# Trace order and buffer counts of the attention/MLP software pipeline in a fused hyperbolic transformer block

A Trainium2 kernel in Tile, reviewed for correctness before it was run.

## The reference

~~~python
import numpy as np
import jax
import jax.numpy as jnp
def _softmax(x, axis=-1):
    return jax.nn.softmax(x, axis=axis)
def _gelu(x):
    return jax.nn.gelu(x, approximate=True)
def _silu(x):
    return jax.nn.silu(x)
def _sigmoid(x):
    return jax.nn.sigmoid(x)
def _layernorm(x, axis=-1, eps=1e-05):
    m = jnp.mean(x, axis=axis, keepdims=True)
    v = jnp.var(x, axis=axis, keepdims=True)
    return (x - m) / jnp.sqrt(v + eps)
def _scatter_add(tgt, idx, src, axis=0):
    return tgt.at[idx].add(src)
def _segment_sum(src, seg, n):
    return jax.ops.segment_sum(src, seg, n)
kernel_name = 'mk_cond_resid_d1_seqx_r4_1c5ae6'
def setup_inputs(seed: int=0):
    np.random.seed(seed)
    _w = jnp.asarray
    def _rec_inputs():
        import jax
        import jax.numpy as jnp
        _rk = jax.random.key(seed)
        x = -5.13e-06 + 0.01765 * jax.random.normal(jax.random.fold_in(_rk, 1), (128, 64, 256), jnp.float32)
        _lenS = 64 - jax.random.randint(jax.random.fold_in(_rk, 7), (128,), 0, max(1, 64 // 4) + 1, jnp.int32)
        _lenS2 = 64 - jax.random.randint(jax.random.fold_in(_rk, 8), (128,), 0, max(1, 64 // 4) + 1, jnp.int32)
        cond_1024 = 0.0061147 + 1.02565 * jax.random.normal(jax.random.fold_in(_rk, 11), (128, 256), jnp.float32)
        return (x, cond_1024)
    x, cond_1024 = _rec_inputs()
    def _L0_cond_setup():
        import math
        import jax, jax.numpy as jnp
        import numpy as np
        EPS = 1e-07
        MAX_TANH_ARG = 1.0 - 1e-05
        def _norm(x):
            return jnp.sqrt(jnp.sum(x * x, axis=-1, keepdims=True)).clip(EPS)
        def logmap0(x):
            n = _norm(x)
            return jnp.arctanh(jnp.clip(n, EPS, MAX_TANH_ARG)) * x / n
        def expmap0(v):
            n = _norm(v)
            return jnp.tanh(n) * v / n
        def mobius_add(x, y):
            x2 = jnp.sum(x * x, -1, keepdims=True)
            y2 = jnp.sum(y * y, -1, keepdims=True)
            xy = jnp.sum(x * y, -1, keepdims=True)
            num = (1 + 2 * xy + y2) * x + (1 - x2) * y
            den = (1 + 2 * xy + x2 * y2).clip(EPS)
            return num / den
        def plin(x, w, b):
            return expmap0(logmap0(x) @ w + b)
        def layer_norm(x, eps=1e-06):
            m = x.mean(-1, keepdims=True)
            v = ((x - m) ** 2).mean(-1, keepdims=True)
            return (x - m) / jnp.sqrt(v + eps)
        def _beta(a, b):
            return math.exp(math.lgamma(a) + math.lgamma(b) - math.lgamma(a + b))
        D, H, FF = (256, 16, 1024)
        HD = D // H
        BETA_N = _beta(D / 2, 0.5)
        BETA_H = _beta(HD / 2, 0.5)
        def _to_heads(p):
            B, S, _ = p.shape
            t = logmap0(p).reshape(B, S, H, HD) * (BETA_H / BETA_N)
            return expmap0(jnp.transpose(t, (0, 2, 1, 3)))
        def _from_heads(ph):
            B, _, S, _ = ph.shape
            t = logmap0(ph) * (BETA_N / BETA_H)
            t = jnp.transpose(t, (0, 2, 1, 3)).reshape(B, S, D)
            return expmap0(t)
        key = jax.random.key(seed)
        ks = jax.random.split(key, 20)
        B, S = (4, 256)
        x = expmap0(0.02 * jax.random.normal(ks[0], (B, S, D), jnp.float32))
        t_emb = jax.random.normal(ks[1], (B, 1, D), jnp.float32)
        g = lambda k, sh: 0.02 * jax.random.normal(k, sh, jnp.float32)
        return {'x': x, 't_emb': t_emb, 'w_q': g(ks[2], (D, D)), 'b_q': jnp.zeros((D,), jnp.float32), 'w_k': g(ks[3], (D, D)), 'b_k': jnp.zeros((D,), jnp.float32), 'w_v': g(ks[4], (D, D)), 'b_v': jnp.zeros((D,), jnp.float32), 'w_o': g(ks[5], (D, D)), 'b_o': jnp.zeros((D,), jnp.float32), 'w_f1': g(ks[6], (D, FF)), 'b_f1': jnp.zeros((FF,), jnp.float32), 'w_f2': g(ks[7], (FF, D)), 'b_f2': jnp.zeros((D,), jnp.float32), 'w_ada': g(ks[8], (D, 6 * D)), 'b_ada': jnp.zeros((6 * D,), jnp.float32)}
    _L0_cond_all = _L0_cond_setup()
    _L0_cond_in = {k: v for k, v in _L0_cond_all.items() if k in ('w_q', 'b_q', 'w_k', 'b_k', 'w_v', 'b_v', 'w_o', 'b_o', 'w_f1', 'b_f1', 'w_f2', 'b_f2', 'w_ada', 'b_ada')}
    del _L0_cond_all
    return {'x': x, 'cond_1024': cond_1024, 'L0_cond_w_q': _L0_cond_in['w_q'], 'L0_cond_b_q': _L0_cond_in['b_q'], 'L0_cond_w_k': _L0_cond_in['w_k'], 'L0_cond_b_k': _L0_cond_in['b_k'], 'L0_cond_w_v': _L0_cond_in['w_v'], 'L0_cond_b_v': _L0_cond_in['b_v'], 'L0_cond_w_o': _L0_cond_in['w_o'], 'L0_cond_b_o': _L0_cond_in['b_o'], 'L0_cond_w_f1': _L0_cond_in['w_f1'], 'L0_cond_b_f1': _L0_cond_in['b_f1'], 'L0_cond_w_f2': _L0_cond_in['w_f2'], 'L0_cond_b_f2': _L0_cond_in['b_f2'], 'L0_cond_w_ada': _L0_cond_in['w_ada'], 'L0_cond_b_ada': _L0_cond_in['b_ada']}
def reference(x, cond_1024, L0_cond_w_q, L0_cond_b_q, L0_cond_w_k, L0_cond_b_k, L0_cond_w_v, L0_cond_b_v, L0_cond_w_o, L0_cond_b_o, L0_cond_w_f1, L0_cond_b_f1, L0_cond_w_f2, L0_cond_b_f2, L0_cond_w_ada, L0_cond_b_ada):
    import jax
    import jax.numpy as jnp
    def _L0_cond_ref(x, t_emb, w_q, b_q, w_k, b_k, w_v, b_v, w_o, b_o, w_f1, b_f1, w_f2, b_f2, w_ada, b_ada):
        import math
        import jax, jax.numpy as jnp
        import numpy as np
        EPS = 1e-07
        MAX_TANH_ARG = 1.0 - 1e-05
        def _norm(x):
            return jnp.sqrt(jnp.sum(x * x, axis=-1, keepdims=True)).clip(EPS)
        def logmap0(x):
            n = _norm(x)
            return jnp.arctanh(jnp.clip(n, EPS, MAX_TANH_ARG)) * x / n
        def expmap0(v):
            n = _norm(v)
            return jnp.tanh(n) * v / n
        def mobius_add(x, y):
            x2 = jnp.sum(x * x, -1, keepdims=True)
            y2 = jnp.sum(y * y, -1, keepdims=True)
            xy = jnp.sum(x * y, -1, keepdims=True)
            num = (1 + 2 * xy + y2) * x + (1 - x2) * y
            den = (1 + 2 * xy + x2 * y2).clip(EPS)
            return num / den
        def plin(x, w, b):
            return expmap0(logmap0(x) @ w + b)
        def layer_norm(x, eps=1e-06):
            m = x.mean(-1, keepdims=True)
            v = ((x - m) ** 2).mean(-1, keepdims=True)
            return (x - m) / jnp.sqrt(v + eps)
        def _beta(a, b):
            return math.exp(math.lgamma(a) + math.lgamma(b) - math.lgamma(a + b))
        D, H, FF = (256, 16, 1024)
        HD = D // H
        BETA_N = _beta(D / 2, 0.5)
        BETA_H = _beta(HD / 2, 0.5)
        def _to_heads(p):
            B, S, _ = p.shape
            t = logmap0(p).reshape(B, S, H, HD) * (BETA_H / BETA_N)
            return expmap0(jnp.transpose(t, (0, 2, 1, 3)))
        def _from_heads(ph):
            B, _, S, _ = ph.shape
            t = logmap0(ph) * (BETA_N / BETA_H)
            t = jnp.transpose(t, (0, 2, 1, 3)).reshape(B, S, D)
            return expmap0(t)
        ada = t_emb @ w_ada + b_ada
        sh_msa, sc_msa, g_msa, sh_mlp, sc_mlp, g_mlp = jnp.split(ada, 6, axis=-1)
        residual = x
        xn = layer_norm(logmap0(x))
        xm = expmap0(xn * (1 + sc_msa) + sh_msa)
        q = _to_heads(plin(xm, w_q, b_q))
        k = _to_heads(plin(xm, w_k, b_k))
        v = _to_heads(plin(xm, w_v, b_v))
        qt, kt, vt = (logmap0(q), logmap0(k), logmap0(v))
        scores = jnp.einsum('bhqd,bhkd->bhqk', qt, kt) / math.sqrt(HD)
        attn = jax.nn.softmax(scores, axis=-1)
        out_h = expmap0(jnp.einsum('bhqk,bhkd->bhqd', attn, vt))
        attn_out = plin(_from_heads(out_h), w_o, b_o)
        attn_t = g_msa * logmap0(attn_out)
        x = mobius_add(residual, expmap0(attn_t))
        residual = x
        xn = layer_norm(logmap0(x))
        xm = expmap0(xn * (1 + sc_mlp) + sh_mlp)
        ff = plin(plin(xm, w_f1, b_f1), w_f2, b_f2)
        ff_t = g_mlp * logmap0(ff)
        return mobius_add(residual, expmap0(ff_t))
    x = x + _L0_cond_ref(x, cond_1024[:, None, :], L0_cond_w_q, L0_cond_b_q, L0_cond_w_k, L0_cond_b_k, L0_cond_w_v, L0_cond_b_v, L0_cond_w_o, L0_cond_b_o, L0_cond_w_f1, L0_cond_b_f1, L0_cond_w_f2, L0_cond_b_f2, L0_cond_w_ada, L0_cond_b_ada)
    return x
~~~

## The kernel before

This version deadlocked:

~~~text
DeadlockException: Deadlock detected!
Tile x4_3179 (needed by I-3180, InstDMACopy from kernel.py::78) is waiting for a slot of tag 'x' of pool 'xp' (bufs=4); all of that tag's slots are held by x0_85, x1_164, x2_399, x3_1547.
Tile n1vv_3691 (needed by I-3692, InstTensorTensor from kernel.py::213) is waiting for a slot of tag 'n1vv' (without tag= or offset=, a tile's tag is its name) of pool 'sm' (bufs=2); all of that tag's slots are held by n1vv_1890, n1vv_585.
Tile x1_2_3072 (needed by I-3970, InstTensorTensor from kernel.py::331) is waiting for a slot of tag 'x1' of pool 'big' (bufs=2); all of that tag's slots are held by x1_0_355, x1_1_1468.
Tile ffm41_4058 (needed by I-4059, InstTensorScalarPtr from kernel.py::610) is waiting for a slot of tag 'w' of pool 'wk' (bufs=2); all of that tag's slots are held by ffm40_4000, wa16_3961.
Tile sela200_4854 (needed by I-4855, InstTensorCopy from kernel.py::321) is waiting for a slot of tag 'sel' of pool 'wk' (bufs=2); all of that tag's slots are held by sela180_4439, sela181_4442.
Tile vea24_5193 (needed by I-5194, InstMemset from kernel.py::406) is waiting for a slot of tag 've' of pool 'wk' (bufs=2); all of that tag's slots are held by vea20_4399, vea22_4800.
Tile ga18_4438 (needed by I-4441, InstMatmult from kernel.py::324) is waiting for a slot of tag 'bank' of pool 'ps' (bufs=4); all of that tag's slots are held by fm41_4041, ga16_3963, gm41_4061, wa18_4431.
[cut]
~~~

~~~python
import math
from contextlib import ExitStack
import concourse.bass as bass
import concourse.tile as tile
from concourse import mybir
from concourse.masks import make_identity
from concourse._compat import with_exitstack
F32 = mybir.dt.float32
I32 = mybir.dt.int32
AF = mybir.ActivationFunctionType
ALU = mybir.AluOpType
AX = mybir.AxisListType
MAXT = 0.9999899864196777
A = math.atanh(MAXT)
EPS = 1e-7
EPS2 = EPS * EPS
LN_EPS = 1e-6
def _beta(a, b):
    return math.exp(math.lgamma(a) + math.lgamma(b) - math.lgamma(a + b))
@with_exitstack
def kernel_body(
    ctx: ExitStack,
    tc: tile.TileContext,
    x: bass.AP,
    cond: bass.AP,
    w_q: bass.AP,
    b_q: bass.AP,
    w_k: bass.AP,
    b_k: bass.AP,
    w_v: bass.AP,
    b_v: bass.AP,
    w_o: bass.AP,
    b_o: bass.AP,
    w_f1: bass.AP,
    b_f1: bass.AP,
    w_f2: bass.AP,
    b_f2: bass.AP,
    w_ada: bass.AP,
    b_ada: bass.AP,
    out: bass.AP,
):
    nc = tc.nc
    P = 128
    B, S, D = x.shape
    H = 16
    HD = D // H
    FF = w_f1.shape[1]
    NJ = FF // P
    NT = B * S // P
    G = min(8, NT)
    NSG = NT // G
    R = _beta(HD / 2, 0.5) / _beta(D / 2, 0.5)
    assert S == 64 and D == 256 and G % 4 == 0 and NT % G == 0
    assert math.sqrt(H) / R < 1.0
    const = ctx.enter_context(tc.tile_pool(name="const", bufs=1))
    xp = ctx.enter_context(tc.tile_pool(name="xp", bufs=4))
    big = ctx.enter_context(tc.tile_pool(name="big", bufs=2))
    wk = ctx.enter_context(tc.tile_pool(name="wk", bufs=2))
    sm = ctx.enter_context(tc.tile_pool(name="sm", bufs=2))
    ps = ctx.enter_context(tc.tile_pool(name="ps", bufs=4, space=bass.MemoryType.PSUM))
    ps_sc = ctx.enter_context(tc.tile_pool(name="ps_sc", bufs=1, space=bass.MemoryType.PSUM))
    def bank(name):
        return ps.tile([P, 512], F32, tag="bank", name=name)
    ident = const.tile([P, P], F32, tag="ident", name="ident")
    make_identity(nc, ident)
    ones = const.tile([P, 1], F32, tag="ones", name="ones")
    nc.vector.memset(ones, 1.0)
    par = const.tile([P, 2], F32, tag="par", name="par")
    nc.vector.tensor_reduce(
        par, ident.rearrange("p (g e s) -> p e g s", e=2, s=HD), AX.XY, ALU.add
    )
    x_t = x.rearrange("(i a) s d -> (a s) i d", a=2)
    out_t = out.rearrange("(i a) s d -> (a s) i d", a=2)
    def load_x(sg):
        t = xp.tile([P, G, D], F32, tag="x", name=f"x{sg}")
        for h in range(2):
            n = G // 2
            nc.sync.dma_start(
                out=t[:, h * n : (h + 1) * n, :],
                in_=x_t[:, sg * G + h * n : sg * G + (h + 1) * n, :],
            )
        return t
    x_first = load_x(0)
    adaT = const.tile([P, 8, B], F32, tag="adaT", name="adaT")
    gate = const.tile([B, 2, D], F32, tag="gate", name="gate")
    cond_sb = wk.tile([B, D], F32, tag="junk_a", name="cond_sb")
    nc.sync.dma_start(out=cond_sb, in_=cond)
    wada = []
    for c in range(2):
        t = wk.tile([P, 6 * D], F32, tag="u", name=f"wada{c}")
        nc.scalar.dma_start(out=t, in_=w_ada[c * P : (c + 1) * P, :])
        wada.append(t)
    badaT = sm.tile([P, 12], F32, tag="badaT", name="badaT", bufs=1)
    nc.sync.dma_start(out=badaT, in_=b_ada.rearrange("(m p) -> p m", p=P))
    bgate = wk.tile([B, 2, D], F32, tag="w", name="bgate")
    for k, c in enumerate((2, 5)):
        nc.sync.dma_start(
            out=bgate[:, k, :], in_=b_ada[c * D : (c + 1) * D].partition_broadcast(B)
        )
    condT = sm.tile([P, 2, B], F32, tag="condT", name="condT", bufs=1)
    cps = bank("cps")
    for c in range(2):
        nc.tensor.transpose(
            cps[:, c * B : (c + 1) * B], cond_sb[:, c * P : (c + 1) * P], ident[:B, :B]
        )
    nc.vector.tensor_copy(condT.rearrange("p c b -> p (c b)"), cps[:, : 2 * B])
    for m in range(8):
        col = m if m < 4 else m + 2
        aps = bank(f"aps{m}")
        for c in range(2):
            nc.tensor.matmul(
                aps[:, :B],
                lhsT=wada[c][:, col * P : (col + 1) * P],
                rhs=condT[:, c, :],
                start=(c == 0),
                stop=(c == 1),
            )
        one = 1.0 if m % 4 >= 2 else 0.0
        nc.vector.tensor_scalar(
            adaT[:, m, :], aps[:, :B], badaT[:, col : col + 1], one, ALU.add, ALU.add
        )
    gps = bank("gps")
    for k, col in enumerate((2, 5)):
        for c in range(2):
            nc.tensor.matmul(
                gps[:B, k * D : (k + 1) * D],
                lhsT=condT[:, c, :],
                rhs=wada[c][:, col * D : (col + 1) * D],
                start=(c == 0),
                stop=(c == 1),
            )
    nc.vector.tensor_tensor(
        gate.rearrange("b k d -> b (k d)"),
        gps[:B, :],
        bgate.rearrange("b k d -> b (k d)"),
        ALU.add,
    )
    wqkv = const.tile([P, 2, 3 * D], F32, tag="wqkv", name="wqkv")
    bqkv = const.tile([P, 3 * D], F32, tag="bqkv", name="bqkv")
    for k, (w, b) in enumerate(((w_q, b_q), (w_k, b_k), (w_v, b_v))):
        nc.scalar.dma_start(
            out=wqkv[:, :, k * D : (k + 1) * D], in_=w.rearrange("(c p) f -> p c f", p=P)
        )
        nc.sync.dma_start(out=bqkv[:, k * D : (k + 1) * D], in_=b.partition_broadcast(P))
    wo = const.tile([P, 2, D], F32, tag="wo", name="wo")
    nc.scalar.dma_start(out=wo, in_=w_o.rearrange("(c p) f -> p c f", p=P))
    bo = const.tile([P, D], F32, tag="bo", name="bo")
    nc.sync.dma_start(out=bo, in_=b_o.partition_broadcast(P))
    w1 = const.tile([P, 2, FF], F32, tag="w1", name="w1")
    nc.scalar.dma_start(out=w1, in_=w_f1.rearrange("(c p) f -> p c f", p=P))
    b1 = const.tile([P, NJ], F32, tag="b1", name="b1")
    nc.sync.dma_start(out=b1, in_=b_f1.rearrange("(j p) -> p j", p=P))
    w2 = const.tile([P, NJ, D], F32, tag="w2", name="w2")
    nc.scalar.dma_start(out=w2, in_=w_f2.rearrange("(j p) f -> p j f", p=P))
    b2 = const.tile([P, D], F32, tag="b2", name="b2")
    nc.sync.dma_start(out=b2, in_=b_f2.partition_broadcast(P))
    def small(tag, shape=None, bufs=None, dtype=F32):
        return sm.tile(shape or [P, G], dtype, tag=tag, name=tag, bufs=bufs)
    def rsqrt(o, ss, tag):
        shape = list(ss.shape)
        ih = small(tag + "i", shape, bufs=1, dtype=I32)
        nc.vector.tensor_scalar(ih, ss.bitcast(I32), 1, None, ALU.logical_shift_right)
        nc.vector.tensor_scalar(o.bitcast(I32), ih, -1.0, float(0x5F3759DF), ALU.mult, ALU.add)
        hx = small(tag + "h", shape, bufs=1)
        nc.vector.tensor_scalar(hx, ss, -0.5, None, ALU.mult)
        t = small(tag + "t", shape, bufs=1)
        for _ in range(3):
            nc.vector.tensor_tensor(t, o, o, ALU.mult)
            nc.vector.tensor_tensor(t, t, hx, ALU.mult)
            nc.vector.scalar_tensor_tensor(o, t, 1.5, o, ALU.add, ALU.mult)
    def clip_factor(o, ss, tag):
        t = small(tag, list(o.shape))
        nc.vector.tensor_scalar(t, ss, EPS2, None, ALU.max)
        r = small(tag + "r", list(o.shape))
        rsqrt(r, t, tag)
        nc.vector.tensor_scalar(o, r, A, 1.0, ALU.mult, ALU.min)
    def atanh16(n, tag):
        for k in range(4):
            yield
            a = small(tag + "at_a", bufs=1)
            nc.vector.tensor_scalar(a, n, -1.0, 1.0, ALU.mult, ALU.add)
            nc.vector.scalar_tensor_tensor(a, n, 1.0, a, ALU.add, ALU.mult)
            c = small(tag + "at_c", bufs=1)
            rsqrt(c, a, tag + "at_r")
            yield
            nc.vector.tensor_tensor(c, c, a, ALU.mult)
            nc.vector.tensor_scalar(c, c, 1.0, None, ALU.add)
            d = small(tag + "at_d", bufs=1)
            nc.vector.reciprocal(d, c)
            m = small(f"{tag}at_n{k}", bufs=1)
            nc.vector.tensor_tensor(m, n, d, ALU.mult)
            n = m
        yield
        n2 = small(tag + "at_n2", bufs=1)
        nc.vector.tensor_tensor(n2, n, n, ALU.mult)
        t = small(tag + "at_t", bufs=1)
        nc.vector.tensor_scalar(t, n2, 1.0 / 15, None, ALU.mult)
        for k in range(6, 0, -1):
            nc.vector.scalar_tensor_tensor(t, t, 1.0 / (2 * k + 1), n2, ALU.add, ALU.mult)
        o = small(tag + "at_o", bufs=1)
        nc.vector.scalar_tensor_tensor(o, t, 1.0, n, ALU.add, ALU.mult)
        return o
    def norm_scalars(src, tag):
        mv = small(tag + "mv", [P, G, 2])
        for i in range(G):
            st = small(tag + "st", [P, 6], bufs=4)
            nc.vector.bn_stats(st, src[:, i, :])
            nc.vector.bn_aggr(mv[:, i, :], st)
            if i % 2:
                yield
        mean, var = mv[:, :, 0], mv[:, :, 1]
        vv = small(tag + "vv")
        nc.vector.tensor_tensor(vv, mean, mean, ALU.mult)
        nc.vector.tensor_tensor(vv, vv, var, ALU.add)
        nc.vector.tensor_scalar(vv, vv, float(D), None, ALU.mult)
        ss = small(tag + "ns_ss", bufs=1)
        nc.vector.tensor_scalar(ss, vv, EPS2, None, ALU.max)
        rn = small(tag + "ns_rn", bufs=1)
        rsqrt(rn, ss, tag + "ns_r")
        yield
        n = small(tag + "ns_n", bufs=1)
        nc.vector.tensor_tensor(n, ss, rn, ALU.mult)
        nc.vector.tensor_scalar(n, n, MAXT, None, ALU.min)
        at = yield from atanh16(n, tag)
        c = small(tag + "ns_c", bufs=1)
        nc.vector.scalar_tensor_tensor(c, at, 16.0, rn, ALU.mult, ALU.mult)
        q = small(tag + "ns_q", bufs=1)
        nc.vector.tensor_tensor(q, c, c, ALU.mult)
        nc.vector.tensor_tensor(q, q, var, ALU.mult)
        nc.vector.tensor_scalar(q, q, LN_EPS, None, ALU.add)
        rq = small(tag + "ns_rq", bufs=1)
        rsqrt(rq, q, tag + "ns_r")
        yield
        s = small(tag + "s")
        nc.vector.tensor_tensor(s, c, rq, ALU.mult)
        o = small(tag + "o")
        nc.vector.scalar_tensor_tensor(o, mean, -1.0, s, ALU.mult, ALU.mult)
        return s, o, vv
    def mobius_scalars(x2, w2s, p2, xpd, tag):
        yield
        fw = small("mo_fw", bufs=1)
        clip_factor(fw, w2s, "mo_cf")
        yield
        m2 = small("mo_m2", bufs=1)
        nc.vector.tensor_tensor(m2, fw, fw, ALU.mult)
        nc.vector.tensor_tensor(m2, m2, p2, ALU.mult)
        nc.vector.tensor_scalar(m2, m2, EPS2, None, ALU.max)
        rn = small("mo_rn", bufs=1)
        rsqrt(rn, m2, "mo_r")
        n = small("mo_n", bufs=1)
        nc.vector.tensor_tensor(n, m2, rn, ALU.mult)
        th = small("mo_th", bufs=1)
        nc.scalar.activation(th, n, AF.Tanh)
        yield
        k = small("mo_k", bufs=1)
        nc.vector.tensor_tensor(k, th, rn, ALU.mult)
        nc.vector.tensor_tensor(k, k, fw, ALU.mult)
        y2 = small("mo_y2", bufs=1)
        nc.vector.tensor_tensor(y2, k, k, ALU.mult)
        nc.vector.tensor_tensor(y2, y2, p2, ALU.mult)
        yield
        xy = small("mo_xy", bufs=1)
        nc.vector.tensor_tensor(xy, k, xpd, ALU.mult)
        t1 = small("mo_t1", bufs=1)
        nc.vector.scalar_tensor_tensor(t1, xy, 2.0, y2, ALU.mult, ALU.add)
        den = small("mo_den", bufs=1)
        nc.vector.tensor_tensor(den, x2, y2, ALU.mult)
        nc.vector.scalar_tensor_tensor(den, xy, 2.0, den, ALU.mult, ALU.add)
        nc.vector.tensor_scalar(den, den, 1.0, EPS, ALU.add, ALU.max)
        rd = small("mo_rd", bufs=1)
        nc.vector.reciprocal(rd, den)
        a = small(tag + "a")
        nc.vector.scalar_tensor_tensor(a, t1, 1.0, rd, ALU.add, ALU.mult)
        b = small(tag + "b")
        nc.vector.tensor_scalar(b, x2, -1.0, 1.0, ALU.mult, ALU.add)
        nc.vector.tensor_tensor(b, b, k, ALU.mult)
        nc.vector.tensor_tensor(b, b, rd, ALU.mult)
        return a, b
    def modulated(src, i, s, o, bi, m, tag, nss):
        xn = wk.tile([P, 2, D], F32, tag="xn", name=f"xn{tag}")
        for t in range(2):
            nc.gpsimd.tensor_scalar(
                xn[:, t, :], src[:, i + t, :], s[:, i + t : i + t + 1], o[:, i + t : i + t + 1],
                ALU.mult, ALU.add,
            )
        tp = bank(f"tp{tag}")
        for c in range(2):
            for t in range(2):
                nc.tensor.transpose(
                    tp[:, c * 256 + t * P : c * 256 + (t + 1) * P],
                    xn[:, t, c * P : (c + 1) * P],
                    ident,
                )
        y = wk.tile([P, 2, 256], F32, tag=f"y{m}", name=f"y{tag}", bufs=1 + m // 4)
        y4 = y.rearrange("p c (b s) -> p c b s", s=S)
        sc = adaT[:, m + 2 : m + 4, bi : bi + 4].unsqueeze(3).to_broadcast([P, 2, 4, S])
        sh = adaT[:, m : m + 2, bi : bi + 4].unsqueeze(3).to_broadcast([P, 2, 4, S])
        nc.vector.tensor_tensor(
            y4, tp.rearrange("p (c b s) -> p c b s", c=2, s=S), sc, ALU.mult
        )
        nc.gpsimd.tensor_tensor(y4, y4, sh, ALU.add)
        ysq = wk.tile([P, 2, 256], F32, tag="sq", name=f"ysq{tag}")
        nc.scalar.activation(ysq, y, AF.Square)
        np_ = bank(f"np{tag}")
        for t in range(2):
            for c in range(2):
                nc.tensor.matmul(
                    np_[:, t : t + 1],
                    lhsT=ysq[:, c, t * P : (t + 1) * P],
                    rhs=ones,
                    start=(c == 0),
                    stop=(c == 1),
                )
        nc.vector.tensor_copy(nss, np_[:, :2])
        return y
    def gated(w, i, k, p, x_row, w2c, p2c, xpc, tag):
        gp = bank(f"g{tag}")
        for t in range(2):
            sel = wk.tile([B, 2, S], F32, tag="sel", name=f"sel{tag}{t}")
            b0 = 2 * (i + t)
            nc.gpsimd.tensor_copy(
                sel, ident[:B, b0 : b0 + 2].unsqueeze(2).to_broadcast([B, 2, S])
            )
            nc.tensor.matmul(
                gp[:, t * D : (t + 1) * D],
                lhsT=sel.rearrange("b a s -> b (a s)"),
                rhs=gate[:, k, :],
                start=True,
                stop=True,
            )
        nc.vector.tensor_tensor(p, w, gp.rearrange("p (t d) -> p t d", t=2), ALU.mult)
        for t in range(2):
            j1 = wk.tile([P, D], F32, tag="junk_a", name=f"j1{tag}{t}")
            nc.scalar.activation(j1, w[:, t, :], AF.Square, accum_out=w2c[:, t : t + 1])
            j2 = wk.tile([P, D], F32, tag="junk_a", name=f"j2{tag}{t}")
            nc.scalar.activation(j2, p[:, t, :], AF.Square, accum_out=p2c[:, t : t + 1])
            j3 = wk.tile([P, D], F32, tag="junk_v", name=f"j3{tag}{t}")
            nc.vector.scalar_tensor_tensor(
                j3, x_row[:, t, :], 1.0, p[:, t, :], ALU.mult, ALU.mult,
                accum_out=xpc[:, t : t + 1],
            )
    def attention_start(sg, xs):
        s, o, x2 = yield from norm_scalars(xs, "n1")
        pg = big.tile([P, G, D], F32, tag="x1", name=f"x1_{sg}")
        return xs, s, o, x2, pg, small("w2c"), small("p2c"), small("xpc")
    def attention_pair(sg, pr, state):
        xs, s, o, x2, pg, w2c, p2c, xpc = state
        if True:
            i = 2 * pr
            gi = sg * G + i
            tag = f"a{gi}"
            nss = small("nss1", [P, 2])
            yT = modulated(xs, i, s, o, 2 * gi, 0, tag, nss)
            fy = small("fy1", [P, 2])
            clip_factor(fy, nss, "cf1")
            yield
            u = wk.tile([P, 2, 3 * D], F32, tag="u", name=f"u{tag}")
            vps = bank(f"v{tag}")
            for t in range(2):
                qk = bank(f"qk{tag}{t}")
                for c in range(2):
                    nc.tensor.matmul(
                        qk,
                        lhsT=yT[:, c, t * P : (t + 1) * P],
                        rhs=wqkv[:, c, 0:512],
                        start=(c == 0),
                        stop=(c == 1),
                    )
                for c in range(2):
                    nc.tensor.matmul(
                        vps[:, t * D : (t + 1) * D],
                        lhsT=yT[:, c, t * P : (t + 1) * P],
                        rhs=wqkv[:, c, 512:768],
                        start=(c == 0),
                        stop=(c == 1),
                    )
                nc.vector.scalar_tensor_tensor(
                    u[:, t, 0:512], qk, fy[:, t : t + 1], bqkv[:, 0:512], ALU.mult, ALU.add
                )
            for t in range(2):
                nc.vector.scalar_tensor_tensor(
                    u[:, t, 512:768], vps[:, t * D : (t + 1) * D], fy[:, t : t + 1],
                    bqkv[:, 512:768], ALU.mult, ALU.add,
                )
            yield
            usq = wk.tile([P, 6, H, HD], F32, tag="usq", name=f"usq{tag}", bufs=1)
            nc.scalar.activation(
                usq.rearrange("p a h e -> p (a h e)"), u.rearrange("p t f -> p (t f)"), AF.Square
            )
            hs = small("hs", [P, 6, H], bufs=1)
            nc.vector.tensor_reduce(hs, usq, AX.X, ALU.add)
            us = small("us", [P, 6])
            nc.vector.tensor_reduce(us, hs, AX.X, ALU.add)
            nc.vector.tensor_scalar(us, us, EPS2, None, ALU.max)
            nc.vector.tensor_scalar(hs, hs, EPS2, None, ALU.max)
            ru = small("ru", [P, 6])
            rsqrt(ru, us, "ru")
            rh = small("rh", [P, 6, H], bufs=1)
            rsqrt(rh, hs, "rh")
            nc.vector.tensor_scalar(us, ru, R * A, R, ALU.mult, ALU.min)
            g = small("g", [P, 6, H])
            nc.vector.scalar_tensor_tensor(
                g, rh, A, us.unsqueeze(2).to_broadcast([P, 6, H]), ALU.mult, ALU.min
            )
            ve = wk.tile([P, 2, H, HD + 1], F32, tag="ve", name=f"ve{tag}")
            nc.gpsimd.memset(ve[:, :, :, HD : HD + 1], R)
            for t in range(2):
                uq = u[:, t, 0:512].rearrange("p (a e) -> p a e", e=HD)
                gq = g[:, 3 * t : 3 * t + 2, :].rearrange("p a h -> p (a h)")
                nc.gpsimd.tensor_tensor(
                    uq, uq, gq.unsqueeze(2).to_broadcast([P, 2 * H, HD]), ALU.mult
                )
                nc.vector.tensor_tensor(
                    ve[:, t, :, 0:HD],
                    u[:, t, 512:768].rearrange("p (h e) -> p h e", e=HD),
                    g[:, 3 * t + 2, :].unsqueeze(2).to_broadcast([P, H, HD]),
                    ALU.mult,
                )
            yield
            kT = wk.tile([P, 2, 2, P], F32, tag="kT", name=f"kT{tag}")
            qx = wk.tile([P, 2, 2, 2, P], F32, tag="qx", name=f"qx{tag}", bufs=1)
            for t in range(2):
                tq = bank(f"tq{tag}{t}")
                for c in range(4):
                    nc.tensor.transpose(
                        tq[:, c * P : (c + 1) * P], u[:, t, c * P : (c + 1) * P], ident
                    )
                tq4 = tq.rearrange("p (a f s) -> p a f s", a=2, f=2)
                for e in range(2):
                    nc.scalar.activation(
                        qx[:, t, :, e, :], tq4[:, 0], AF.Copy, scale=par[:, e : e + 1]
                    )
                nc.vector.tensor_copy(kT[:, t], tq4[:, 1])
            yield
            sc = ps_sc.tile([P, 4, 2, 2, 2, S], F32, tag="sc", name=f"sc{tag}")
            for t in range(2):
                for hf in range(2):
                    for b in range(2):
                        for rg in range(4):
                            rows = slice(32 * rg, 32 * rg + 32)
                            toks = slice(S * b, S * b + S)
                            nc.tensor.matmul(
                                sc[toks, rg, t, hf],
                                lhsT=kT[rows, t, hf, toks],
                                rhs=qx[rows, t, hf, :, toks],
                                start=True,
                                stop=True,
                            )
            pt = wk.tile([P, 4, 2, 2, 2, S], F32, tag="pt", name=f"pt{tag}", bufs=1)
            nc.scalar.activation(
                pt.rearrange("p r t f e s -> p (r t f e s)"),
                sc.rearrange("p r t f e s -> p (r t f e s)"),
                AF.Exp,
                scale=1.0 / math.sqrt(HD),
            )
            yield
            z = wk.tile([P, 2, H, HD], F32, tag="z", name=f"z{tag}", bufs=1)
            for t in range(2):
                av = bank(f"av{tag}{t}")
                avh = av[:, : H * (HD + 1)].rearrange("p (h e) -> p h e", e=HD + 1)
                for h in range(H):
                    hf, rg, e = h // 8, (h % 8) // 2, h % 2
                    for b in range(2):
                        toks = slice(S * b, S * b + S)
                        nc.tensor.matmul(
                            avh[toks, h, :],
                            lhsT=pt[toks, rg, t, hf, e, :],
                            rhs=ve[toks, t, h, :],
                            start=True,
                            stop=True,
                        )
                rd = small("rd", [P, H, 1])
                nc.vector.reciprocal(rd, avh[:, :, HD : HD + 1])
                nc.vector.tensor_tensor(
                    z[:, t], avh[:, :, 0:HD], rd.to_broadcast([P, H, HD]), ALU.mult
                )
            yield
            tz = bank(f"tz{tag}")
            zf = z.rearrange("p t h e -> p t (h e)")
            for c in range(2):
                for t in range(2):
                    nc.tensor.transpose(
                        tz[:, c * 256 + t * P : c * 256 + (t + 1) * P],
                        zf[:, t, c * P : (c + 1) * P],
                        ident,
                    )
            zT = wk.tile([P, 2, 256], F32, tag="zT", name=f"zT{tag}")
            nc.scalar.copy(zT.rearrange("p c s -> p (c s)"), tz)
            yield
            wps = bank(f"w{tag}")
            for t in range(2):
                for c in range(2):
                    nc.tensor.matmul(
                        wps[:, t * D : (t + 1) * D],
                        lhsT=zT[:, c, t * P : (t + 1) * P],
                        rhs=wo[:, c, :],
                        start=(c == 0),
                        stop=(c == 1),
                    )
            w = wk.tile([P, 2, D], F32, tag="w", name=f"w{tag}")
            nc.vector.tensor_tensor(
                w, wps.rearrange("p (t d) -> p t d", t=2),
                bo.unsqueeze(1).to_broadcast([P, 2, D]), ALU.add,
            )
            gated(
                w, gi, 0, pg[:, i : i + 2, :], xs[:, i : i + 2, :],
                w2c[:, i : i + 2], p2c[:, i : i + 2], xpc[:, i : i + 2], tag,
            )
    def attention_finish(sg, state):
        xs, s, o, x2, pg, w2c, p2c, xpc = state
        a, b = yield from mobius_scalars(x2, w2c, p2c, xpc, "m1")
        for i in range(G):
            ax = wk.tile([P, D], F32, tag="ax", name=f"ax{sg}_{i}")
            if i % 2 == 0:
                yield
            nc.gpsimd.tensor_scalar(ax, xs[:, i, :], a[:, i : i + 1], 1.0, ALU.mult, ALU.mult)
            nc.vector.scalar_tensor_tensor(
                pg[:, i, :], pg[:, i, :], b[:, i : i + 1], ax, ALU.mult, ALU.add
            )
        return pg
    def mlp_start(sg, xs, x1):
        s, o, x2 = yield from norm_scalars(x1, "n2")
        pg = big.tile([P, G, D], F32, tag="p2", name=f"p2_{sg}", bufs=1)
        return xs, x1, s, o, x2, pg, small("w2d"), small("p2d"), small("xpd")
    def mlp_quad(sg, qd, state):
        xs, x1, s, o, x2, pg, w2c, p2c, xpc = state
        if True:
            i0 = 4 * qd
            tag = f"m{sg * G + i0}"
            nss = small("nss2", [P, 4])
            ys = [
                modulated(
                    x1, i0 + 2 * k, s, o, 2 * (sg * G + i0 + 2 * k), 4, f"{tag}{k}",
                    nss[:, 2 * k : 2 * k + 2],
                )
                for k in range(2)
            ]
            fy = small("fy2", [P, 4])
            clip_factor(fy, nss, "cf2")
            yield
            fb = bank(f"fb{tag}")
            for t in range(4):
                nc.tensor.matmul(
                    fb[:, t * P : (t + 1) * P],
                    lhsT=fy[:, t : t + 1].to_broadcast([P, P]),
                    rhs=ident,
                    start=True,
                    stop=True,
                )
            yT = wk.tile([P, 2, 512], F32, tag="yT", name=f"yT{tag}")
            for k in range(2):
                nc.vector.tensor_tensor(
                    yT[:, :, k * 256 : (k + 1) * 256],
                    ys[k],
                    fb[:, k * 256 : (k + 1) * 256].unsqueeze(1).to_broadcast([P, 2, 256]),
                    ALU.mult,
                )
            yield
            hT = []
            hacc = wk.tile([P, 512], F32, tag="hacc", name=f"hacc{tag}")
            for j in range(NJ):
                hp = bank(f"hp{tag}{j}")
                for c in range(2):
                    nc.tensor.matmul(
                        hp,
                        lhsT=w1[:, c, j * P : (j + 1) * P],
                        rhs=yT[:, c, :],
                        start=(c == 0),
                        stop=(c == 1),
                    )
                hj = wk.tile([P, 512], F32, tag="hT", name=f"hT{tag}{j}", bufs=NJ + 2)
                nc.scalar.activation(hj, hp, AF.Identity, bias=b1[:, j : j + 1])
                hT.append(hj)
                if j % 2:
                    yield
                if j == 0:
                    nc.gpsimd.tensor_tensor(hacc, hj, hj, ALU.mult)
                else:
                    hq = wk.tile([P, 512], F32, tag="hq", name=f"hq{tag}{j}")
                    nc.scalar.activation(hq, hj, AF.Square)
                    nc.gpsimd.tensor_tensor(hacc, hacc, hq, ALU.add)
            hn = bank(f"hn{tag}")
            for t in range(4):
                nc.tensor.matmul(
                    hn[:, t : t + 1],
                    lhsT=hacc[:, t * P : (t + 1) * P],
                    rhs=ones,
                    start=True,
                    stop=True,
                )
            fh = small("fh", [P, 4])
            clip_factor(fh, hn[:, 0:4], "cf3")
            for k in range(2):
                yield
                i = i0 + 2 * k
                fp = bank(f"f{tag}{k}")
                for t in range(2):
                    tt = 2 * k + t
                    for j in range(NJ):
                        nc.tensor.matmul(
                            fp[:, t * D : (t + 1) * D],
                            lhsT=hT[j][:, tt * P : (tt + 1) * P],
                            rhs=w2[:, j, :],
                            start=(j == 0),
                            stop=(j == NJ - 1),
                        )
                f = wk.tile([P, 2, D], F32, tag="w", name=f"ff{tag}{k}")
                for t in range(2):
                    tt = 2 * k + t
                    nc.vector.scalar_tensor_tensor(
                        f[:, t, :], fp[:, t * D : (t + 1) * D], fh[:, tt : tt + 1], b2,
                        ALU.mult, ALU.add,
                    )
                gated(
                    f, sg * G + i, 1, pg[:, i : i + 2, :], x1[:, i : i + 2, :],
                    w2c[:, i : i + 2], p2c[:, i : i + 2], xpc[:, i : i + 2], f"{tag}{k}",
                )
    def mlp_finish(sg, state):
        xs, x1, s, o, x2, pg, w2c, p2c, xpc = state
        a, b = yield from mobius_scalars(x2, w2c, p2c, xpc, "m2")
        for i in range(G):
            ax = wk.tile([P, D], F32, tag="ax", name=f"bx{sg}_{i}")
            if i % 2 == 0:
                yield
            nc.vector.scalar_tensor_tensor(
                ax, x1[:, i, :], a[:, i : i + 1], xs[:, i, :], ALU.mult, ALU.add
            )
            nc.vector.scalar_tensor_tensor(
                pg[:, i, :], pg[:, i, :], b[:, i : i + 1], ax, ALU.mult, ALU.add
            )
            if i % 4 == 3:
                g0 = sg * G + i - 3
                nc.sync.dma_start(out=out_t[:, g0 : g0 + 4, :], in_=pg[:, i - 3 : i + 1, :])
    SKEW = 4
    state, mstate = {}, {}
    xt = {0: x_first}
    def start(sg):
        if sg + 1 < NSG:
            xt[sg + 1] = load_x(sg + 1)
        state[sg] = yield from attention_start(sg, xt[sg])
    def finish_and_mlp(sg):
        yield from attention_finish(sg, state[sg])
        st = yield from mlp_start(sg, xt[sg], state[sg][4])
        for qd in range(G // 4):
            yield
            yield from mlp_quad(sg, qd, st)
        yield from mlp_finish(sg, st)
    def attention_all(behind):
        active, prep = [], start(0)
        n = tick = 0
        while n < NSG * (G // 2) or active:
            if n < NSG * (G // 2) and tick % SKEW == 0:
                sg, pr = divmod(n, G // 2)
                if pr == 0:
                    for _ in prep:
                        pass
                    prep = None
                    if sg + 1 < NSG:
                        prep = start(sg + 1)
                active.append((sg, pr, attention_pair(sg, pr, state[sg])))
                n += 1
            for entry in list(active):
                sg, pr, gen = entry
                if not step(gen):
                    active.remove(entry)
                    if pr == G // 2 - 1:
                        behind.append(finish_and_mlp(sg))
                yield
            if prep is not None:
                step(prep)
            tick += 1
    def step(gen):
        return next(gen, "end") != "end"
    behind = []
    att = attention_all(behind)
    while step(att) or behind:
        if behind and not step(behind[0]):
            behind.pop(0)
_INS = ["x", "cond_1024"] + [
    "L0_cond_" + n
    for n in (
        "w_q b_q w_k b_k w_v b_v w_o b_o w_f1 b_f1 w_f2 b_f2 w_ada b_ada".split()
    )
]
def kernel(**inputs):
    import numpy as _np
    import concourse.bacc as _bacc
    import concourse.tile as _tile
    from concourse import mybir as _mybir
    from concourse.bass_utils import run_bass_kernel_spmd as _run
    nc = _bacc.Bacc("TRN2", target_bir_lowering=False, num_devices=1)
    arrays, args = {}, []
    for name in _INS:
        a = _np.ascontiguousarray(inputs[name])
        arrays[f"in_{name}_dram"] = a
        args.append(
            nc.dram_tensor(
                f"in_{name}_dram", a.shape, _mybir.dt.from_np(a.dtype), kind="ExternalInput"
            ).ap()
        )
    shape = tuple(inputs["x"].shape)
    args.append(nc.dram_tensor("out_0_dram", shape, _mybir.dt.float32, kind="ExternalOutput").ap())
    with _tile.TileContext(nc) as tc:
        kernel_body(tc, *args)
    r = _run(nc, [arrays], core_ids=[0])
    return r.results[0]["out_0_dram"]
~~~

## The change

The kernel pipelines attention pairs of one group of eight row tiles with the MLP of the previous group by stepping Python generators. The revision bounds how far attention may run ahead: before a group starts, follow-up work two groups back is traced to its end, and only then are the group's `x1` tile and accumulators created. Follow-up work is also stepped twice per attention step, so that it normally finishes in time. The per-group scalars `vv`, `s` and `o` get three buffers to cover the groups alive at once, and `mv` drops to one to pay for part of that.

~~~diff
--- before.py
+++ after.py
@@ -200,17 +200,17 @@
         o = small(tag + "at_o", bufs=1)
         nc.vector.scalar_tensor_tensor(o, t, 1.0, n, ALU.add, ALU.mult)
         return o
     def norm_scalars(src, tag):
-        mv = small(tag + "mv", [P, G, 2])
+        mv = small(tag + "mv", [P, G, 2], bufs=1)
         for i in range(G):
             st = small(tag + "st", [P, 6], bufs=4)
             nc.vector.bn_stats(st, src[:, i, :])
             nc.vector.bn_aggr(mv[:, i, :], st)
             if i % 2:
                 yield
         mean, var = mv[:, :, 0], mv[:, :, 1]
-        vv = small(tag + "vv")
+        vv = small(tag + "vv", bufs=3)
         nc.vector.tensor_tensor(vv, mean, mean, ALU.mult)
         nc.vector.tensor_tensor(vv, vv, var, ALU.add)
         nc.vector.tensor_scalar(vv, vv, float(D), None, ALU.mult)
         ss = small(tag + "ns_ss", bufs=1)
@@ -230,11 +230,11 @@
         nc.vector.tensor_scalar(q, q, LN_EPS, None, ALU.add)
         rq = small(tag + "ns_rq", bufs=1)
         rsqrt(rq, q, tag + "ns_r")
         yield
-        s = small(tag + "s")
+        s = small(tag + "s", bufs=3)
         nc.vector.tensor_tensor(s, c, rq, ALU.mult)
-        o = small(tag + "o")
+        o = small(tag + "o", bufs=3)
         nc.vector.scalar_tensor_tensor(o, mean, -1.0, s, ALU.mult, ALU.mult)
         return s, o, vv
     def mobius_scalars(x2, w2s, p2, xpd, tag):
         yield
@@ -340,10 +340,9 @@
                 accum_out=xpc[:, t : t + 1],
             )
     def attention_start(sg, xs):
         s, o, x2 = yield from norm_scalars(xs, "n1")
-        pg = big.tile([P, G, D], F32, tag="x1", name=f"x1_{sg}")
-        return xs, s, o, x2, pg, small("w2c"), small("p2c"), small("xpc")
+        return xs, s, o, x2
     def attention_pair(sg, pr, state):
         xs, s, o, x2, pg, w2c, p2c, xpc = state
         if True:
             i = 2 * pr
@@ -653,8 +652,12 @@
                 sg, pr = divmod(n, G // 2)
                 if pr == 0:
                     for _ in prep:
                         pass
+                    while behind and behind[0][0] <= sg - 2:
+                        follow()
+                    pg = big.tile([P, G, D], F32, tag="x1", name=f"x1_{sg}")
+                    state[sg] += (pg, small("w2c"), small("p2c"), small("xpc"))
                     prep = None
                     if sg + 1 < NSG:
                         prep = start(sg + 1)
                 active.append((sg, pr, attention_pair(sg, pr, state[sg])))
@@ -663,20 +666,25 @@
                 sg, pr, gen = entry
                 if not step(gen):
                     active.remove(entry)
                     if pr == G // 2 - 1:
-                        behind.append(finish_and_mlp(sg))
+                        behind.append((sg, finish_and_mlp(sg)))
                 yield
             if prep is not None:
                 step(prep)
             tick += 1
     def step(gen):
         return next(gen, "end") != "end"
+    def follow():
+        if behind and not step(behind[0][1]):
+            behind.pop(0)
     behind = []
     att = attention_all(behind)
-    while step(att) or behind:
-        if behind and not step(behind[0]):
-            behind.pop(0)
+    while step(att):
+        for _ in range(2):
+            follow()
+    while behind:
+        follow()
 _INS = ["x", "cond_1024"] + [
     "L0_cond_" + n
     for n in (
         "w_q b_q w_k b_k w_v b_v w_o b_o w_f1 b_f1 w_f2 b_f2 w_ada b_ada".split()
~~~

## The check

The check is the build for the chip, then a run in the instruction-level simulator with its race detector on. The run must end, and the outputs must be finite and agree with the reference within bounds. The ways it can end:

A. it passes
B. a data race: two accesses to the same memory (SBUF, PSUM or DRAM) that nothing orders, a PSUM bank conflict among them
C. a semaphore race: a wait that different increments can meet, or an increment or clear that is not ordered with a wait and can change what the wait sees
D. deadlock or hang: instructions wait on each other for ever, whether the build finds the cycle, the simulator stops, or the run times out
E. NaN or inf turns up in an output or on the way
F. wrong values: finite, but they differ from the reference by more than the check allows
G. a read of memory that was never written or still holds another tile's data, or an access out of bounds
H. the build refuses the kernel: no space, an operand or instruction that the hardware rules do not allow, or a check of the builder such as low-precision accumulation
I. the chip stops the program with an error

## The review, before the run

**Slots and deadlock (highest risk).** Slots are granted per tag in code order. The build therefore cannot deadlock if, in traced order, the tile `bufs` earlier is fully used before each first write. NT = 64, G = 8 and NSG = 8.

An attention pair has eight segments and SKEW is 4. The last pair of group g starts at tick 16g+12 and ends at tick 16g+19. Group g's follow-up is therefore queued at tick 16(g+1)+3, well before group g+2 starts at 16(g+2). The drain `while behind and behind[0][0] <= sg - 2` cannot miss an entry that is not queued yet.

With every follow-up up to sg-2 traced, the long-lived tags are:
- `x1`, bufs=2: `x1_{sg}` is first written in `gated` of group sg. `x1_{sg-2}` was last read in `mlp_finish(sg-2)`, already traced. Safe.
- `w2c`, `p2c`, `xpc`, bufs=2: the same argument holds.
- `x`, bufs=4: `start(sg+1)` loads `x_{sg+2}`, which needs the slot of `x_{sg-2}`. Its last read is in `mlp_finish(sg-2)`. Exactly four are alive, so this is tight but valid.
- `n1vv`, `n1s`, `n1o`, bufs=3: the prep for sg+1 needs the slots of sg-2, which are done.
- `n1mv`, bufs=1: it is read only inside `norm_scalars`, and `for _ in prep` finishes that before the next prep exists.
- `n2*`, `p2` (bufs=1) and `mo_*`: only `behind[0]` is ever stepped, so these uses are sequential.

Tags that live across yields inside a pair, against a lag of four segments:
- `y0` lives in segments 0–1, `u` in 1–3, `ve` in 2–5 with two buffers, and `qx` in 3–4.
- `pt` lives in 4–5, `z` in 5–6 and `zT` in 6–7.
- None overlaps its successor beyond its count.

Tags shared by attention and MLP (`w`, `sel`, `junk_a`, `junk_v`, `xn`, `sq`, `bank`) open and close within one segment. The peak on `bank` is two: `vps` with `qk` t=0 or `qk` t=1. That breaks the old cycle from `w` through `x1` to the MLP. `hT` needs 8 of 10 slots, and `y4` needs 2 of 2.

`n1at_n2` names both the k=2 quotient and the later square. The quotient's last read is in the k=3 trip, so one slot is enough.

**Generator mechanics.** `state[sg] += (...)` extends the four-element tuple to eight before `attention_pair` or `attention_finish` unpacks it. `follow` and `behind` are bound before `att` first runs. `follow` inside `attention_all` steps a different generator, so nothing is re-entered. The final `while behind` drains the tail.

**Space.** My count is about 201.5 kB for `const`, `xp`, `big` and `wk`, plus under 9 kB for `sm`. The Trainium skill's SBUF page gives about 208 KiB usable. The change adds 192 B and saves 128 B per partition. PSUM is 4 + 4 banks, exactly full as before.

**PSUM and races.** Each `rg` of `sc` is 2·2·2·64 fp32, one bank, so the four row groups write different banks. The `b` halves write different quadrants. The `av` row tiles also write disjoint quadrants. Each accumulation group in `vps`, `np_`, `wps` and `fp` closes before the next `start` in its bank, so the clearing of written-bits described on the skill's PSUM page does no harm. Semaphores are Tile's.

**Uninitialised reads.** `ve` gets its last column from `memset` and the rest from the multiply. All eight columns of `w2c`, `p2c` and `xpc` are written before `mobius_scalars`. `avh` covers 16·17 = 272 columns on all partitions.

**Numerics.** Nothing arithmetic changed. The per-head clip, the factor `R` in the denominator column, the Möbius coefficients and the final `x + ...` match the reference. Exponents stay below about A²/4 ≈ 9.3. `rsqrt` inputs are floored at `EPS2`, `LN_EPS` or 1 − MAXT².

**Least trust.** The place is the drain at `pr == 0`, since the `x`, `x1` and `n1*` counts all depend on it with no slack. The tick count above closes it. What remains is unchanged code that the deadlocked build never ran.

Chances: A 79%, B 3%, C 1%, D 6%, E 1%, F 5%, G 1%, H 3%, I 1%.

Forecast: A.

## The result

The version passed the check.

## Why

The printed deadlock and the new trace order decide most of this. By their names, `x1_0_355`, `x1_1_1468` and `x1_2_3072` belong to groups 0, 1 and 2.

**Old order.** I-3970 first writes `x1_2_3072`. It comes before I-4059 in code order, and the group-0 `mlp_finish`, the last reader of `x1_0_355`, comes later still. So group 2's attention waited for group 0's MLP. That MLP could not get on, because `ffm41_4058` wanted a `w` slot and `wa16_3961`, earlier in code order, held one while its own `gated` multiply waited for `x1_2_3072`. The messages for `x4_3179` and `n1vv_3691` have the same shape: a first write traced ahead of a last read it depends on. The list is cut, so why `ffm40_4000` kept its slot is not shown.

**What orders `x1` and `x` now.** `while behind and behind[0][0] <= sg - 2:` runs before group sg's first pair and before `prep = start(sg + 1)`. `x1_{sg}` (bufs=2) takes the slot of `x1_{sg-2}`. `start(sg+1)` loads `x_{sg+2}` (bufs=4) into the slot of `x_{sg-2}`. The last reads of both are in `mlp_finish(sg-2)`, already traced. Moving the `big.tile` call matters little: the old message shows a tile numbered 3072 first needed at I-3970, so the first write counts.

**Pace.** A follow-up has 8 yields in the attention finish, 15 in `norm_scalars`, 18 in the two quads and 8 in `mlp_finish`: 49 yields, 50 steps. Group g's is queued at tick 16(g+1)+3. Two pairs are live per tick, so 26 attention steps remain before group g+2 starts. At two follows each that is 52, so the drain should normally find nothing left. The old single follow gave 26 for 50 steps, and the backlog grew.

With neither the drain nor the doubled rate, the old order returns. With the doubled rate alone, three more yields in the follow-up would leave work untraced at the group boundary. Neither variant was run.

**Scalars.** `n1vv` (bufs=3) for group sg+1 reuses group sg-2's slot. By the same count two buffers would also have been in order under the new pace, but with a margin of three follow steps, less than one tick. `s` and `o` are last read in attention's first segments, so their third buffer looks like slack on the `n1` side. `n1mv` (bufs=1) is safe because `for _ in prep` ends one preparation before the next is made.

**Shared tags.** `w`, `sel`, `junk_a` and `bank` tiles are opened and closed between two yields. A yield between `w = wk.tile(...)` and `gated(...)` could leave that `w` tile holding a slot while the other side's tiles of the tag are traced. Not run. The deadlocked version already kept these tags within one segment, so this alone did not prevent the cycle.

**Values and memory.** The change touches no arithmetic. All of `w2c`, `p2c` and `xpc` is written by the four pairs before `mobius_scalars` reads it.

**Not settled.** The earlier version stopped at the build, so this is the only run of the numerics shown. No run drops the drain, the doubled rate or the extra buffers singly, so which of them was necessary is an argument from counting.

## On a chip

The simulator pass may not show the error of the chip's spline tables for `AF.Exp` and `AF.Tanh`; the Trainium skill's page "ScalarE: Activation LUTs" gives measured errors up to 165 ULP for exp. Whether the check's bounds would still hold there rests on nothing shown, and neither does the speed of the new interleaving.

## The review in hindsight

The forecast was right. The deciding step was to state the traced-order rule, that the build cannot deadlock if each first write comes after every use of the tile `bufs` earlier, and to apply it tag by tag. It was paired with the tick count showing that group g's follow-up is queued at 16(g+1)+3, before group g+2 starts at 16(g+2). The remark that shared tags open and close within one segment is true, but it was as true of the deadlocked version; the `w` link of the old cycle is broken by the new order of `x1`.

One real gap: the review never counted follow-up steps. It says the `x`, `x1` and `n1*` counts "all depend on" the drain "with no slack". Counting the yields gives 50 steps against 52 available, so the doubled stepping alone keeps the order and the drain is a backstop. The place of their last reads, in attention's first segments, makes the third buffers of `n1s` and `n1o` look like slack. The gap did not affect the forecast, since the drain guarantees the order whatever the pace, but it left unexplained why the old single-step loop fell behind.

## What to carry to other kernels

When interleaved generators share buffer tags, write down for each tag the traced position of the first write and of the last read of the tile `bufs` earlier; the deadlock above came from first writes traced ahead of those reads. Count the steps the trailing stage needs per group against the steps it is given, and put an explicit drain where the leading stage claims a new slot. Keep tiles of tags shared by both stages within one step, so that neither stage holds such a slot across a yield.
